# Semaphore waits ahead of the Vector-engine layer-norm statistics in the software-pipelined MLP phase

A Trainium2 kernel in raw Bass, reviewed for correctness before it was run.

## The reference

~~~python
import numpy as np
import jax
import jax.numpy as jnp
def _softmax(x, axis=-1):
    return jax.nn.softmax(x, axis=axis)
def _gelu(x):
    return jax.nn.gelu(x, approximate=True)
def _silu(x):
    return jax.nn.silu(x)
def _sigmoid(x):
    return jax.nn.sigmoid(x)
def _layernorm(x, axis=-1, eps=1e-05):
    m = jnp.mean(x, axis=axis, keepdims=True)
    v = jnp.var(x, axis=axis, keepdims=True)
    return (x - m) / jnp.sqrt(v + eps)
def _scatter_add(tgt, idx, src, axis=0):
    return tgt.at[idx].add(src)
def _segment_sum(src, seg, n):
    return jax.ops.segment_sum(src, seg, n)
kernel_name = 'mk_gnn_ffn_d1_gnn_r8_b5e63f'
def setup_inputs(seed: int=0):
    np.random.seed(seed)
    _w = jnp.asarray
    def _rec_inputs():
        import jax
        import jax.numpy as jnp
        _gk = jax.random.key(seed)
        x = -6.415e-05 + 1 * jax.random.normal(jax.random.fold_in(_gk, 1), (6250, 512), jnp.float32)
        src = jax.random.randint(jax.random.fold_in(_gk, 2), (100000,), 0, 6250, jnp.int32)
        dst = jnp.minimum((6250 * jax.random.uniform(jax.random.fold_in(_gk, 3), (100000,)) ** 2.0).astype(jnp.int32), 49999)
        _o = jnp.argsort(dst, stable=True)
        src = src[_o]
        dst = dst[_o]
        return (x, src, dst)
    x, src, dst = _rec_inputs()
    def _L0_gnn_setup():
        import jax, jax.numpy as jnp
        import numpy as np
        N, E, DM, H, DFF = (2500, 80000, 512, 8, 256)
        DK = DM // H
        def _layernorm(x, g, b, eps=1e-05):
            mu = jnp.mean(x, axis=-1, keepdims=True)
            var = jnp.mean(jnp.square(x - mu), axis=-1, keepdims=True)
            return (x - mu) * jax.lax.rsqrt(var + eps) * g + b
        key = jax.random.key(seed)
        ks = jax.random.split(key, 12)
        s = 0.02
        h = jax.random.normal(ks[0], (N, DM), dtype=jnp.float32)
        src = jax.random.randint(ks[1], (E,), 0, N, dtype=jnp.int32)
        dst = jnp.sort(jax.random.randint(ks[2], (E,), 0, N, dtype=jnp.int32))
        return {'h': h, 'src': src, 'dst': dst, 'Wq': jax.random.normal(ks[3], (DM, DM), dtype=jnp.float32) * s, 'Wk': jax.random.normal(ks[4], (DM, DM), dtype=jnp.float32) * s, 'Wv': jax.random.normal(ks[5], (DM, DM), dtype=jnp.float32) * s, 'Wo': jax.random.normal(ks[6], (DM, DM), dtype=jnp.float32) * s, 'ln1_g': jnp.ones((DM,), jnp.float32), 'ln1_b': jnp.zeros((DM,), jnp.float32), 'ln2_g': jnp.ones((DM,), jnp.float32), 'ln2_b': jnp.zeros((DM,), jnp.float32), 'W1': jax.random.normal(ks[7], (DM, DFF), dtype=jnp.float32) * s, 'b1': jnp.zeros((DFF,), jnp.float32), 'W2': jax.random.normal(ks[8], (DFF, DM), dtype=jnp.float32) * s, 'b2': jnp.zeros((DM,), jnp.float32)}
    _L0_gnn_all = _L0_gnn_setup()
    _L0_gnn_in = {k: v for k, v in _L0_gnn_all.items() if k in ('Wq', 'Wk', 'Wv', 'Wo', 'ln1_g', 'ln1_b', 'ln2_g', 'ln2_b', 'W1', 'b1', 'W2', 'b2')}
    del _L0_gnn_all
    def _L0_ffn_setup():
        import jax, jax.numpy as jnp
        import numpy as np
        MARK_AX = 0
        OPCODE_BASE = 16
        OP_SHL = OPCODE_BASE + 23
        OP_SHR = OPCODE_BASE + 24
        ALU_LO = 64
        ALU_HI = 80
        AX_CARRY_LO = 96
        OUTPUT_LO = 128
        OUTPUT_HI = 144
        B, SEQ, D = (8, 4096, 512)
        key = jax.random.key(seed)
        ks = jax.random.split(key, 6)
        x = jax.random.uniform(ks[0], (B, SEQ, D), dtype=jnp.float32) * 0.4
        mark = (jax.random.uniform(ks[1], (B, SEQ)) < 0.75).astype(jnp.float32)
        op_sel = jax.random.randint(ks[2], (B, SEQ), 0, 3)
        lo = jax.random.randint(ks[3], (B, SEQ), 0, 16)
        hi = jax.random.randint(ks[4], (B, SEQ), 0, 16)
        sa = jax.random.randint(ks[5], (B, SEQ), 0, 16)
        oh = lambda idx: jax.nn.one_hot(idx, 16, dtype=jnp.float32)
        x = x.at[..., MARK_AX].set(mark)
        x = x.at[..., OP_SHL].set((op_sel == 1).astype(jnp.float32))
        x = x.at[..., OP_SHR].set((op_sel == 2).astype(jnp.float32))
        x = x.at[..., ALU_LO:ALU_LO + 16].set(oh(lo))
        x = x.at[..., ALU_HI:ALU_HI + 16].set(oh(hi))
        x = x.at[..., AX_CARRY_LO:AX_CARRY_LO + 16].set(oh(sa))
        return {'x_bd': x}
    _L0_ffn_all = _L0_ffn_setup()
    _L0_ffn_in = {k: v for k, v in _L0_ffn_all.items() if k in ()}
    del _L0_ffn_all
    return {'x': x, 'src': src, 'dst': dst, 'L0_gnn_Wq': _L0_gnn_in['Wq'], 'L0_gnn_Wk': _L0_gnn_in['Wk'], 'L0_gnn_Wv': _L0_gnn_in['Wv'], 'L0_gnn_Wo': _L0_gnn_in['Wo'], 'L0_gnn_ln1_g': _L0_gnn_in['ln1_g'], 'L0_gnn_ln1_b': _L0_gnn_in['ln1_b'], 'L0_gnn_ln2_g': _L0_gnn_in['ln2_g'], 'L0_gnn_ln2_b': _L0_gnn_in['ln2_b'], 'L0_gnn_W1': _L0_gnn_in['W1'], 'L0_gnn_b1': _L0_gnn_in['b1'], 'L0_gnn_W2': _L0_gnn_in['W2'], 'L0_gnn_b2': _L0_gnn_in['b2']}
def reference(x, src, dst, L0_gnn_Wq, L0_gnn_Wk, L0_gnn_Wv, L0_gnn_Wo, L0_gnn_ln1_g, L0_gnn_ln1_b, L0_gnn_ln2_g, L0_gnn_ln2_b, L0_gnn_W1, L0_gnn_b1, L0_gnn_W2, L0_gnn_b2):
    import jax
    import jax.numpy as jnp
    def _L0_gnn_ref(h, src, dst, Wq, Wk, Wv, Wo, ln1_g, ln1_b, ln2_g, ln2_b, W1, b1, W2, b2):
        import jax, jax.numpy as jnp
        import numpy as np
        N, E, DM, H, DFF = (2500, 80000, 512, 8, 256)
        DK = DM // H
        def _layernorm(x, g, b, eps=1e-05):
            mu = jnp.mean(x, axis=-1, keepdims=True)
            var = jnp.mean(jnp.square(x - mu), axis=-1, keepdims=True)
            return (x - mu) * jax.lax.rsqrt(var + eps) * g + b
        n = h.shape[0]
        q = (h @ Wq).reshape(n, H, DK)
        k = (h @ Wk).reshape(n, H, DK)
        v = (h @ Wv).reshape(n, H, DK)
        e = jnp.einsum('ehd,ehd->eh', k[src], q[dst]) / np.sqrt(DK).astype(np.float32)
        m = jax.ops.segment_max(e, dst, num_segments=n)
        ex = jnp.exp(e - m[dst])
        z = jax.ops.segment_sum(ex, dst, num_segments=n)
        attn = ex / z[dst]
        a = jax.ops.segment_sum(attn[:, :, None] * v[src], dst, num_segments=n)
        a = a.reshape(n, DM)
        o = a @ Wo
        x = _layernorm(h + o, ln1_g, ln1_b)
        f = jax.nn.relu(x @ W1 + b1) @ W2 + b2
        return _layernorm(x + f, ln2_g, ln2_b)
    def _L0_ffn_ref(x_bd):
        import jax, jax.numpy as jnp
        import numpy as np
        MARK_AX = 0
        OPCODE_BASE = 16
        OP_SHL = OPCODE_BASE + 23
        OP_SHR = OPCODE_BASE + 24
        ALU_LO = 64
        ALU_HI = 80
        AX_CARRY_LO = 96
        OUTPUT_LO = 128
        OUTPUT_HI = 144
        B, SEQ, D = (8, 4096, 512)
        hot = x_bd > 0.5
        first16 = lambda off: jnp.argmax(hot[..., off:off + 16], axis=-1).astype(jnp.int32)
        lo = first16(ALU_LO)
        hi = first16(ALU_HI)
        sa = first16(AX_CARRY_LO)
        val = lo + 16 * hi
        shl = jnp.left_shift(val, sa) & 255
        shr = jnp.right_shift(val, sa)
        mark = hot[..., MARK_AX]
        is_shl = hot[..., OP_SHL]
        is_shr = jnp.logical_and(hot[..., OP_SHR], jnp.logical_not(is_shl))
        act_shl = jnp.logical_and(mark, is_shl)
        act_shr = jnp.logical_and(mark, is_shr)
        active = jnp.logical_or(act_shl, act_shr)
        res = jnp.where(act_shl, shl, jnp.where(act_shr, shr, 0))
        res = jnp.clip(res, 0, 255)
        rlo = res & 15
        rhi = res >> 4
        amp = 2.0 * active.astype(x_bd.dtype)
        add_lo = amp[..., None] * jax.nn.one_hot(rlo, 16, dtype=x_bd.dtype)
        add_hi = amp[..., None] * jax.nn.one_hot(rhi, 16, dtype=x_bd.dtype)
        out = x_bd.at[..., OUTPUT_LO:OUTPUT_LO + 16].add(add_lo)
        out = out.at[..., OUTPUT_HI:OUTPUT_HI + 16].add(add_hi)
        return out
    x = x + _L0_gnn_ref(_layernorm(x, axis=-1), src, dst, L0_gnn_Wq, L0_gnn_Wk, L0_gnn_Wv, L0_gnn_Wo, L0_gnn_ln1_g, L0_gnn_ln1_b, L0_gnn_ln2_g, L0_gnn_ln2_b, L0_gnn_W1, L0_gnn_b1, L0_gnn_W2, L0_gnn_b2)
    x = x + _L0_ffn_ref(_layernorm(x, axis=-1)[None])[0]
    return x
_drawn_inputs = setup_inputs
def setup_inputs(seed=0):
    import zlib
    import numpy as np
    out = dict(_drawn_inputs(seed))
    spreads = {'L0_gnn_ln1_g': (1.0, 0.2),
     'L0_gnn_ln1_b': (0.0, 0.1),
     'L0_gnn_ln2_g': (1.0, 0.2),
     'L0_gnn_ln2_b': (0.0, 0.1),
     'L0_gnn_b1': (0.0, 0.712),
     'L0_gnn_b2': (0.0, 0.1)}
    factors = {'L0_gnn_Wq': 8.0, 'L0_gnn_Wk': 8.0}
    for name, (base, spread) in spreads.items():
        noise = np.random.default_rng([zlib.crc32(name.encode()), seed]).standard_normal(out[name].shape)
        drawn = base * np.exp(spread * noise) if base else spread * noise
        out[name] = jnp.asarray(drawn.astype(out[name].dtype))
    for name, factor in factors.items():
        out[name] = (out[name] * factor).astype(out[name].dtype)
    return out
~~~

## The kernel before

This version failed with a data race:

~~~text
RaceCondition: Single-core race (core 0)
READ(y) without proper synchronization with prior op WRITE(y) which is DVE instruction #2602, but this READ is only synchronized with DVE instructions through #2601.
Prior Instruction I-5593 : DVE TensorTensor wait:S[h_ready]>=1 out=[dt.float32@y_set:[[512, 128], [1, 512]]] in=[dt.float32@h5_set:[[512, 128], [1, 512]], dt.float32@ps_o_set:[[1024, 128], [1, 512]]] op=AluOpType.add  update:S[y_ready]++1
Current Instruction I-5594 : DVE BNStats out=[dt.float32@st0_set:[[6, 128], [1, 6]]] in=[dt.float32@y_set:[[512, 128], [1, 512]]]  update:S[ln0_stats]++1
~~~

Parts that the change does not touch are left out, as marked.

~~~python
from contextlib import ExitStack
import concourse.bass as bass
from concourse import mybir
from concourse.alu_op_type import AluOpType as ALU
F32, F32R, BF16, I32 = mybir.dt.float32, mybir.dt.float32r, mybir.dt.bfloat16, mybir.dt.int32
ACT = mybir.ActivationFunctionType
X_AXIS = mybir.AxisListType.X
P = 128
NODES, DM, HEADS, DFF, EDGES = 6250, 512, 8, 256, 100000
DK = DM // HEADS
KC = DM // P
FC = DFF // P
NODE_TILES = -(-NODES // P)
HALVES = 2
EDGE_TILE = HALVES * P
EDGE_TILES = -(-EDGES // EDGE_TILE)
RING = 8
STEPS = -(-(EDGE_TILES + NODE_TILES - 1) // RING) * RING
CHUNKS = P // HEADS
CHUNK_STEPS = -(-STEPS // CHUNKS)
SCAN_STEPS = CHUNKS * CHUNK_STEPS
SEQ = CHUNK_STEPS * EDGE_TILE
STEP_BLOCKS = -(-SCAN_STEPS // P)
NOWHERE = 8191
BIG = 1e30
EPS = 1e-5
GATHERS = 4
PRODS = 4
ONEHOTS = 4
LEAD = 2
STATS, MOMENTS = 6, 2
MARK, OP_SHL, OP_SHR, ALU_LO, AX_CARRY_LO, OUTPUT_LO, LANES = 0, 16 + 23, 16 + 24, 64, 96, 128, 16
READ_COLS = ((MARK, 1), (OP_SHL, 2), (ALU_LO, AX_CARRY_LO + LANES - ALU_LO))
U_COLS = sum(width for _, width in READ_COLS)
# ... lines 35 to 61 left out
class Place:
    def __init__(self, nc, ctx):
        self.nc, self.ctx = nc, ctx
    def sb(self, name, shape, dtype=F32):
        return self.ctx.enter_context(self.nc.sbuf_tensor(name, shape, dtype))
    def ps(self, name, shape, dtype=F32):
        return self.ctx.enter_context(self.nc.psum_tensor(name, shape, dtype))
    def sem(self, name):
        return self.ctx.enter_context(self.nc.semaphore(name))
# ... lines 71 to 501 left out
V_AT, V_KEPT_AT = 3, 3
# ... lines 503 to 507 left out
def phase3_softmax(nc, c, flags_dram):
    with ExitStack() as ctx:
# ... lines 510 to 534 left out
        PARTS = 4
# ... lines 536 to 592 left out
            act.wait_ge(starts_in, 16 * HEADS)
            act.activation(top, starts, ACT.Copy, accum_out=crossed[:, 0:1]).then_inc(crossings, 1)
            act.wait_ge(ends_in, 16 * HEADS)
            act.wait_ge(crossings, 1)
            act.activation(top, ends, ACT.Copy, accum_out=crossed[:, 1:2]).then_inc(crossings, 1)
            for n, cols in enumerate(part):
                act.wait_ge(less_max, n + 1)
                act.activation(seq[:, cols], seq[:, cols], ACT.Exp, scale=DK ** -0.5).then_inc(expd, 1)
            for g in range(groups):
                act.wait_ge(back_turned, g + 1)
                act.activation(columns[:, :, 4 * g:4 * g + 4],
                               ps_back[:, g % 2, :, :].rearrange("p q m -> p m q"), ACT.Copy).then_inc(back_kept, 1)
        @block.gpsimd
        def _(pool):
            pool.memset(nodes[:, 3 * SEQ:], 0.0).then_inc(cleared, 1)
            pool.wait_ge(scan_done, at["top"])
            pool.memset(fwd, 0.0).then_inc(cleared, 1)
            pool.memset(nodes[:, 2 * SEQ:3 * SEQ], 0.0).then_inc(cleared, 1)
            pool.wait_ge(less_max, PARTS)
            pool.memset(top, 0.0).then_inc(cleared, 1)
        @block.tensor
        def _(pe):
            for g in range(groups):
                past(pe, sunk, g - 1)
                for q in range(4):
                    end = pe.transpose(ps_t[:, g % 2, q, :], columns[:, :, 4 * g + q], c["ident"][:, :])
                end.then_inc(turned, 1)
            for n in range(2):
                pe.wait_ge(scan_done, at[n])
                for a in range(2):
                    end = pe.transpose(ps_last[:, a, :], last[:, a:a + 1], c["ident"][:, :])
                end.then_inc(last_turned, 1)
                pe.wait_ge(scan_done, at["row", n])
                pe.matmul(ps_carry[:, :], carry_row[:, :], c["ones"][0:1, 0:1], start=True, stop=True).then_inc(carry_turned, 1)
            for g in range(groups):
                pe.wait_ge(expd, (g + 1) * 4 * P * PARTS // SEQ + ((g + 1) * 4 * P * PARTS % SEQ > 0))
                past(pe, back_kept, g - 1)
                for q in range(4):
                    col = (4 * g + q) * P
                    end = pe.transpose(ps_back[:, g % 2, q, :], seq[:, col:col + P], c["ident"][:, :])
                end.then_inc(back_turned, 1)
def phase4_aggregate(nc, c, v_dram):
    with ExitStack() as ctx:
        pl = Place(nc, ctx)
        SUMS = 4
        ring = pl.sb("ring4", [P, RING, HALVES], I32)
        rows = pl.sb("v_rows", [P, GATHERS, HALVES * DM])
        far = pl.sb("far4", [P, HALVES, P])
        onehot = pl.sb("onehot4", [P, ONEHOTS, HALVES, P])
        prod = pl.sb("prod4", [P, 4, HALVES * DM])
        ps_a = pl.ps("ps_a", [P, SUMS, DM])
        ps_z = pl.ps("ps_z", [P, SUMS, DM])[:, :, 0:HEADS]
        z_set, z_added = pl.sem("z_set"), pl.sem("z_added")
        index_ready, gathered = pl.sem("index_ready4"), pl.sems("v_gathered", GATHERS)
        far_ready, onehot_ready, prod_ready, summed, added = [
            pl.sem(n) for n in ("far_ready4", "onehot_ready4", "prod_ready4", "summed", "added")]
        block = ctx.enter_context(nc.Block())
        nodes = c["q"]
        weights = c["edge_heads"].rearrange("p (h s j) -> p j h s", h=HEADS, j=HALVES)
        @block.scalar
        def _(act):
            def turn(t):
                distance, mark = make_onehots(act, c, far, onehot, far_ready, onehot_ready, summed, t, 2)
                distance()
                copy_index(act, c, ring, index_ready, gathered, t)
                mark()
            turns(act, STEPS, RING, 2, turn)
        @block.gpsimd
        def _(pool):
            gather_rows(pool, v_dram, rows, ring, index_ready, prod_ready, gathered)
        @block.vector
        def _(dve):
            dve.memset(c["z"][:, :], 0.0).then_inc(z_set, 1)
            dve.wait_ge(z_set, 1)
            tiles = []
            def turn(t):
                if t.k == 0:
                    tiles.append(node_tiles_of_round(nc, dve, c, t.round, LEAD))
                for s, k, r in t(0):
                    dve.wait_ge(gathered[k % GATHERS], (use_of(k, r, RING, GATHERS) + 1) * 32)
                    past(dve, summed, s - 3)
                    dve.tensor_tensor(prod[:, k % 4, :].rearrange("p (j h d) -> p j h d", d=DK, j=HALVES),
                                      rows[:, k % GATHERS, :].rearrange("p (j h d) -> p j h d", d=DK, j=HALVES),
                                      weights[:, :, :, bass.ds(s, 1)].to_broadcast([P, HALVES, HEADS, DK]),
                                      ALU.mult).then_inc(prod_ready, 1)
                for s, k, r in t(LEAD):
                    tile = tiles[-1][t.k]
                    dve.wait_ge(summed, s + 1)
                    past(dve, added, s)
                    dve.tensor_tensor(nodes[:, bass.ds(tile * DM, DM)], nodes[:, bass.ds(tile * DM, DM)],
                                      ps_a[:, k % SUMS, :], ALU.add).then_inc(added, 1)
                    past(dve, z_added, s)
                    dve.tensor_tensor(c["z"][:, bass.ds(tile * HEADS, HEADS)], c["z"][:, bass.ds(tile * HEADS, HEADS)],
                                      ps_z[:, k % SUMS, :], ALU.add).then_inc(z_added, 1)
            turns(dve, STEPS, RING, LEAD, turn)
        @block.tensor
        def _(pe):
            def turn(t):
                for s, k, r in t(0):
                    pe.wait_ge(onehot_ready, s + 1)
                    pe.wait_ge(prod_ready, s + 1)
                    past(pe, added, s - SUMS + 1)
                    past(pe, z_added, s - SUMS + 1)
                    for j in range(HALVES):
                        pe.matmul(ps_z[:, k % SUMS, :], onehot[:, k % ONEHOTS, j, :],
                                  weights[:, j, :, bass.ds(s, 1)].rearrange("p h s -> p (h s)"), start=j == 0, stop=j == HALVES - 1)
                    for j in range(HALVES):
                        last = pe.matmul(ps_a[:, k % SUMS, :], onehot[:, k % ONEHOTS, j, :],
                                         prod[:, k % 4, j * DM:(j + 1) * DM], start=j == 0, stop=j == HALVES - 1)
                    last.then_inc(summed, 1)
            turns(pe, STEPS, RING, 0, turn)
def phase5_mlp(nc, c, x, wo, w1, w2, b1, rows_dram):
    with ExitStack() as ctx:
        pl = Place(nc, ctx)
        weights = {n: (pl.sb(n + "_high", [P, k, m], F32R), pl.sb(n + "_low", [P, k, m], F32R))
                   for n, k, m in (("wo", KC, DM), ("w1", KC, DFF), ("w2", FC, DM))}
        b1_s = pl.sb("b1_s", [P, FC])
        bc = pl.sb("row_constants", [P, 5, DM])
        xt = pl.sb("xt5", [P, 4, DM])
        a_now = pl.sb("a_now", [P, DM])
        aT_high, aT_low = pl.sb("aT_high", [P, 2, DM], F32R), pl.sb("aT_low", [P, 2, DM], F32R)
        h, y, n1, g1, x1 = [pl.sb(n, [P, DM]) for n in ("h5", "y", "n1", "g1", "x1")]
        x1b = pl.sb("x1b", [P, 2, DM])
        x1T_high, x1T_low = pl.sb("x1T_high", [P, DM], F32R), pl.sb("x1T_low", [P, DM], F32R)
        f1T = pl.sb("f1T", [P, FC * P])
        f1T_high, f1T_low = pl.sb("f1T_high", [P, FC * P], F32R), pl.sb("f1T_low", [P, FC * P], F32R)
        r2, n2, g2, xb, xp, u = [pl.sb(n, [P, DM]) for n in ("r2", "n2", "g2", "xb", "xp", "u")]
        st = [pl.sb(f"st{i}", [P, STATS]) for i in range(3)]
        mo = [pl.sb(f"mo{i}", [P, MOMENTS]) for i in range(3)]
        root = [pl.sb(f"root{i}", [P, 1]) for i in range(3)]
        rs = [pl.sb(f"rs{i}", [P, 2]) for i in range(3)]
        ps_t = pl.ps("ps_aT", [P, DM])
        ps_o = pl.ps("ps_o", [P, 2, DM])
        ps_t1 = pl.ps("ps_x1T", [P, DM])
        ps_f1 = pl.ps("ps_f1", [P, FC * P])
        ps_f2 = pl.ps("ps_f2", [P, DM])
        names = ("a_divided a_turned aT_high_ready aT_low_ready o_done h_ready y_ready n1_ready g1_ready x1_ready x1b_ready "
                 "x1_turned x1T_high_ready x1T_low_ready f1_done f1T_ready f1T_high_ready f1T_low_ready f2_done r_ready "
                 "n2_ready g2_ready xb_ready xp_ready u_ready out_ready u_kept w_staged w_high_ready w_low_ready rows_in z_raised z_inverted").split()
        S = {n: pl.sem(n) for n in names}
        x_in = pl.sems("x_in5", 4)
        w_in = pl.sems("w_in5", 3)
        ln = [{k: pl.sem(f"ln{i}_{k}") for k in ("stats", "moments", "root", "rstd", "shift")} for i in range(3)]
        block = ctx.enter_context(nc.Block())
        nodes, u_cols = c["q"], c["u_cols"]
        @block.sync
        def _(sp):
            stage = xt[:, :, :].rearrange("p a n -> p (a n)")
            sp.dma_start(stage.rearrange("p (c n) -> p c n", c=KC), wo.rearrange("(c p) n -> p c n", p=P)).then_inc(w_in[0], 16)
            for j, row in enumerate(rows_dram):
                sp.dma_start(bc[:, j, :], row.rearrange("(a n) -> a n", a=1).to_broadcast([P, DM])).then_inc(S["rows_in"], 16)
            sp.dma_start(b1_s[:, :], b1).then_inc(S["rows_in"], 16)
            sp.wait_ge(S["w_low_ready"], 1)
            sp.dma_start(stage[:, 0:KC * DFF].rearrange("p (c n) -> p c n", c=KC), w1.rearrange("(c p) n -> p c n", p=P)).then_inc(w_in[1], 16)
            sp.dma_start(stage[:, KC * DFF:].rearrange("p (c n) -> p c n", c=FC), w2.rearrange("(c p) n -> p c n", p=P)).then_inc(w_in[2], 16)
            sp.wait_ge(S["w_low_ready"], 3)
            def turn(t):
                for i, k, r in t(0):
                    past(sp, S["xb_ready"], i - 3)
                    past(sp, S["h_ready"], i - 3)
                    sp.dma_start(xt[:, k, :], x[bass.ds(i * P, P), :]).then_inc(x_in[k], 16)
            turns(sp, NODE_TILES, 4, 0, turn)
        def staged_weights():
            stage = xt[:, :, :].rearrange("p a n -> p (a n)")
            for n, (name, cols) in enumerate((("wo", stage), ("w1", stage[:, 0:KC * DFF]), ("w2", stage[:, KC * DFF:]))):
                high, low = (w[:, :, :].rearrange("p a n -> p (a n)") for w in weights[name])
                yield n, cols, high, low
        @block.vector
        def _(dve):
            for n, cols, high, low in staged_weights():
                dve.wait_ge(S["w_high_ready"], n + 1)
                dve.tensor_tensor(low, cols, high.bitcast(F32), ALU.subtract).then_inc(S["w_low_ready"], 1)
            def statistics(j, i, src):
                past(dve, ln[j]["shift"], i)
                dve.bn_stats(st[j][:, :], src).then_inc(ln[j]["stats"], 1)
            def scale_and_shift(j, i, used):
                dve.wait_ge(ln[j]["root"], i + 1)
                past(dve, used, i)
                dve.reciprocal(rs[j][:, 0:1], root[j][:, :]).then_inc(ln[j]["rstd"], 1)
                dve.wait_ge(ln[j]["rstd"], i + 1)
                dve.scalar_tensor_tensor(rs[j][:, 1:2], mo[j][:, 0:1], -1.0, rs[j][:, 0:1], ALU.mult, ALU.mult).then_inc(ln[j]["shift"], 1)
            def aggregate(j, i):
                dve.wait_ge(ln[j]["stats"], i + 1)
                apart(dve)
                dve.bn_aggr(mo[j][:, :], st[j][:, :]).then_inc(ln[j]["moments"], 1)
            def turn(t):
                for i, k, r in t(2):
                    dve.wait_ge(S["x1T_high_ready"], i + 1)
                    past(dve, S["f1_done"], i)
                    dve.tensor_tensor(x1T_low[:, :], ps_t1[:, :], x1T_high[:, :].bitcast(F32), ALU.subtract).then_inc(S["x1T_low_ready"], 1)
                for i, k, r in t(1):
                    aggregate(0, i)
                for i, k, r in t(3):
                    dve.wait_ge(S["f2_done"], i + 1)
                    dve.wait_ge(S["x1b_ready"], i + 1)
                    past(dve, S["n2_ready"], i)
                    dve.tensor_tensor(r2[:, :], x1b[:, k % 2, :], ps_f2[:, :], ALU.add).then_inc(S["r_ready"], 1)
                for i, k, r in t(1):
                    scale_and_shift(0, i, S["n1_ready"])
                for i, k, r in t(3):
                    statistics(1, i, r2[:, :])
                for i, k, r in t(0):
                    dve.wait_ge(S["aT_high_ready"], i + 1)
                    past(dve, S["o_done"], i - 1)
                    dve.tensor_tensor(aT_low[:, k % 2, :], ps_t[:, :], aT_high[:, k % 2, :].bitcast(F32), ALU.subtract).then_inc(S["aT_low_ready"], 1)
                for i, k, r in t(3):
                    aggregate(1, i)
                for i, k, r in t(1):
                    dve.wait_ge(S["n1_ready"], i + 1)
                    past(dve, S["x1_ready"], i)
                    dve.tensor_tensor(g1[:, :], n1[:, :], bc[:, 0, :], ALU.mult).then_inc(S["g1_ready"], 1)
                for i, k, r in t(4):
                    statistics(2, i, xp[:, :])
                    aggregate(2, i)
                for i, k, r in t(3):
                    scale_and_shift(1, i, S["n2_ready"])
                for i, k, r in t(4):
                    scale_and_shift(2, i, S["u_ready"])
                for i, k, r in t(2):
                    dve.wait_ge(S["f1T_high_ready"], i + 1)
                    past(dve, S["f2_done"], i)
                    dve.tensor_tensor(f1T_low[:, :], f1T[:, :], f1T_high[:, :].bitcast(F32), ALU.subtract).then_inc(S["f1T_low_ready"], 1)
                for i, k, r in t(3):
                    dve.wait_ge(S["n2_ready"], i + 1)
                    past(dve, S["xp_ready"], i)
                    dve.tensor_tensor(g2[:, :], n2[:, :], bc[:, 2, :], ALU.mult).then_inc(S["g2_ready"], 1)
                for i, k, r in t(0):
                    dve.wait_ge(S["o_done"], i + 1)
                    dve.wait_ge(S["h_ready"], i + 1)
                    past(dve, S["n1_ready"], i)
                    dve.tensor_tensor(y[:, :], h[:, :], ps_o[:, k % 2, :], ALU.add).then_inc(S["y_ready"], 1)
                    statistics(0, i, y[:, :])
            dve.tensor_scalar(c["z"][:, :], c["z"][:, :], 1e-30, None, ALU.max).then_inc(S["z_raised"], 1)
            dve.wait_ge(S["z_raised"], 1)
            dve.reciprocal(c["z"][:, :], c["z"][:, :]).then_inc(S["z_inverted"], 1)
            dve.wait_ge(S["rows_in"], 16 * 6)
            turns(dve, NODE_TILES, 4, 4, turn)
        @block.scalar
        def _(act):
            for n, cols, high, low in staged_weights():
                act.wait_ge(w_in[n], 16)
                act.activation(high, cols, ACT.Copy).then_inc(S["w_high_ready"], 1)
            def take_root(j, i):
                act.wait_ge(ln[j]["moments"], i + 1)
                past(act, ln[j]["rstd"], i)
                act.activation(root[j][:, :], mo[j][:, 1:2], ACT.Sqrt, bias=c["eps"][:, :]).then_inc(ln[j]["root"], 1)
            def turn(t):
                for i, k, r in t(1):
                    take_root(0, i)
                for i, k, r in t(0):
                    act.wait_ge(S["a_turned"], i + 1)
                    past(act, S["o_done"], i - 1)
                    act.activation(aT_high[:, k % 2, :], ps_t[:, :], ACT.Copy).then_inc(S["aT_high_ready"], 1)
                for i, k, r in t(1):
                    act.wait_ge(ln[0]["shift"], i + 1)
                    past(act, S["g1_ready"], i)
                    act.activation(n1[:, :], y[:, :], ACT.Identity, bias=rs[0][:, 1:2], scale=rs[0][:, 0:1]).then_inc(S["n1_ready"], 1)
                for i, k, r in t(0):
                    act.wait_ge(x_in[k], (r + 1) * 16)
                    past(act, S["y_ready"], i)
                    act.activation(h[:, :], xt[:, k, :], ACT.Identity, bias=c["ln0"][:, bass.ds(2 * i + 1, 1)],
                                   scale=c["ln0"][:, bass.ds(2 * i, 1)]).then_inc(S["h_ready"], 1)
                for i, k, r in t(2):
                    act.wait_ge(S["f1_done"], i + 1)
                    past(act, S["f1T_low_ready"], i)
                    for f in range(FC):
                        last = act.activation(f1T[:, f * P:(f + 1) * P], ps_f1[:, f * P:(f + 1) * P], ACT.Relu, bias=b1_s[:, f:f + 1])
                    last.then_inc(S["f1T_ready"], 1)
                for i, k, r in t(3):
                    take_root(1, i)
                for i, k, r in t(2):
                    act.wait_ge(S["f1T_ready"], i + 1)
                    past(act, S["f2_done"], i)
                    act.activation(f1T_high[:, :], f1T[:, :], ACT.Copy).then_inc(S["f1T_high_ready"], 1)
                for i, k, r in t(4):
                    take_root(2, i)
                for i, k, r in t(3):
                    act.wait_ge(ln[1]["shift"], i + 1)
                    past(act, S["g2_ready"], i)
                    act.activation(n2[:, :], r2[:, :], ACT.Identity, bias=rs[1][:, 1:2], scale=rs[1][:, 0:1]).then_inc(S["n2_ready"], 1)
                for i, k, r in t(4):
                    act.wait_ge(ln[2]["shift"], i + 1)
                    past(act, S["out_ready"], i)
                    past(act, S["u_kept"], i)
                    act.activation(u[:, :], xp[:, :], ACT.Identity, bias=rs[2][:, 1:2], scale=rs[2][:, 0:1]).then_inc(S["u_ready"], 1)
                for i, k, r in t(1):
                    act.wait_ge(S["x1_turned"], i + 1)
                    past(act, S["f1_done"], i)
                    act.activation(x1T_high[:, :], ps_t1[:, :], ACT.Copy).then_inc(S["x1T_high_ready"], 1)
                for i, k, r in t(4):
                    act.wait_ge(S["u_ready"], i + 1)
                    for n, (first, width) in enumerate(READ_COLS):
                        at = sum(w for _, w in READ_COLS[:n])
                        last = act.activation(u_cols[:, bass.ds(i * U_COLS + at, width)], u[:, first:first + width], ACT.Copy)
                    last.then_inc(S["u_kept"], 1)
            act.wait_ge(S["rows_in"], 16 * 6)
            turns(act, NODE_TILES, 4, 4, turn)
        @block.gpsimd
        def _(pool):
            def turn(t):
                for i, k, r in t(0):
                    past(pool, S["a_turned"], i)
                    pool.tensor_tensor(a_now[:, :].rearrange("p (h d) -> p h d", d=DK),
                                       nodes[:, bass.ds(i * DM, DM)].rearrange("p (h d) -> p h d", d=DK),
                                       c["z"][:, bass.ds(i * HEADS, HEADS)].unsqueeze(2).to_broadcast([P, HEADS, DK]),
                                       ALU.mult).then_inc(S["a_divided"], 1)
                for i, k, r in t(4):
                    pool.wait_ge(S["g2_ready"], i + 1)
                    pool.wait_ge(S["xb_ready"], i + 1)
                    past(pool, S["out_ready"], i)
                    past(pool, S["u_ready"], i)
                    pool.tensor_tensor(xp[:, :], g2[:, :], xb[:, :], ALU.add).then_inc(S["xp_ready"], 1)
                for i, k, r in t(3):
                    pool.wait_ge(x_in[k], (r + 1) * 16)
                    past(pool, S["xp_ready"], i)
                    pool.tensor_tensor(xb[:, :], xt[:, k, :], bc[:, 3, :], ALU.add).then_inc(S["xb_ready"], 1)
                for i, k, r in t(1):
                    pool.wait_ge(S["g1_ready"], i + 1)
                    past(pool, S["x1_turned"], i)
                    past(pool, S["x1b_ready"], i)
                    pool.tensor_tensor(x1[:, :], g1[:, :], bc[:, 1, :], ALU.add).then_inc(S["x1_ready"], 1)
                    pool.wait_ge(S["x1_ready"], i + 1)
                    past(pool, S["r_ready"], i - 1)
                    pool.tensor_tensor(x1b[:, k % 2, :], x1[:, :], bc[:, 4, :], ALU.add).then_inc(S["x1b_ready"], 1)
                for i, k, r in t(4):
                    pool.wait_ge(S["u_ready"], i + 1)
                    pool.tensor_tensor(nodes[:, bass.ds(i * DM, DM)], xp[:, :], u[:, :], ALU.add).then_inc(S["out_ready"], 1)
            pool.wait_ge(S["z_inverted"], 1)
            pool.wait_ge(S["rows_in"], 16 * 6)
            turns(pool, NODE_TILES, 4, 4, turn)
        @block.tensor
        def _(pe):
            def turn(t):
                for i, k, r in t(0):
                    pe.wait_ge(S["a_divided"], i + 1)
                    past(pe, S["aT_low_ready"], i)
                    for n in range(KC):
                        end = pe.transpose(ps_t[:, n * P:(n + 1) * P], a_now[:, n * P:(n + 1) * P], c["ident"][:, :])
                    end.then_inc(S["a_turned"], 1)
                for i, k, r in t(2):
                    pe.wait_ge(S["x1T_low_ready"], i + 1)
                    past(pe, S["f1T_ready"], i)
                    for f in range(FC):
                        end = split_product(pe, ps_f1[:, f * P:(f + 1) * P],
                                            lambda n: weights["w1"][0][:, n, f * P:(f + 1) * P], lambda n: weights["w1"][1][:, n, f * P:(f + 1) * P],
                                            lambda n: x1T_high[:, n * P:(n + 1) * P], lambda n: x1T_low[:, n * P:(n + 1) * P], KC)
                    end.then_inc(S["f1_done"], 1)
                for i, k, r in t(0):
                    pe.wait_ge(S["aT_low_ready"], i + 1)
                    past(pe, S["y_ready"], i - 1)
                    split_product(pe, ps_o[:, k % 2, :],
                                  lambda n: aT_high[:, k % 2, n * P:(n + 1) * P], lambda n: aT_low[:, k % 2, n * P:(n + 1) * P],
                                  lambda n: weights["wo"][0][:, n, :], lambda n: weights["wo"][1][:, n, :], KC).then_inc(S["o_done"], 1)
                for i, k, r in t(1):
                    pe.wait_ge(S["x1_ready"], i + 1)
                    past(pe, S["x1T_low_ready"], i)
                    for n in range(KC):
                        end = pe.transpose(ps_t1[:, n * P:(n + 1) * P], x1[:, n * P:(n + 1) * P], c["ident"][:, :])
                    end.then_inc(S["x1_turned"], 1)
                for i, k, r in t(2):
                    pe.wait_ge(S["f1T_low_ready"], i + 1)
                    past(pe, S["r_ready"], i)
                    split_product(pe, ps_f2[:, :],
                                  lambda n: f1T_high[:, n * P:(n + 1) * P], lambda n: f1T_low[:, n * P:(n + 1) * P],
                                  lambda n: weights["w2"][0][:, n, :], lambda n: weights["w2"][1][:, n, :], FC).then_inc(S["f2_done"], 1)
            pe.wait_ge(S["w_low_ready"], 3)
            turns(pe, NODE_TILES, 4, 4, turn)
def phase6_shift(nc, c, out):
    with ExitStack() as ctx:
        pl = Place(nc, ctx)
        T = NODE_TILES
        G = 3
        hot = pl.sb("hot", [P, T, G, LANES])
        back = pl.sb("back", [P, LANES])
        first = pl.sb("first", [P, T, G])
        found = pl.sb("found", [P, T, G])
        lane = pl.sb("lane", [P, T, G])
        value = pl.sb("value", [P, T])
        value_i = pl.sb("value_i", [P, T], I32)
        by_i = pl.sb("by_i", [P, T], I32)
        left_i = pl.sb("left_i", [P, 2, T], I32)
        shifted = pl.sb("shifted", [P, 2, T])
        op = pl.sb("op", [P, 3, T])
        act_l = pl.sb("act_l", [P, T])
        not_l = pl.sb("not_l", [P, T])
        act_r = pl.sb("act_r", [P, T])
        active = pl.sb("active", [P, T])
        res = pl.sb("res", [P, 2, T])
        sum_i = pl.sb("sum_i", [P, T], I32)
        nib_i = pl.sb("nib_i", [P, 2, T], I32)
        nib = pl.sb("nib", [P, 2, T])
        add = pl.sb("add", [P, T, 2, LANES])
        vec, stored = pl.sem("vector_done6"), pl.sem("stored")
        block = ctx.enter_context(nc.Block())
        u = c["u_cols"].rearrange("p (t u) -> p t u", u=U_COLS)
        nodes = c["q"].rearrange("p (t d) -> p t d", d=DM)
        done = [0]
        @block.vector
        def _(dve):
            def linked(instruction):
                instruction.then_inc(vec, 1)
                done[0] += 1
                dve.wait_ge(vec, done[0])
            lanes = u[:, :, 3:3 + G * LANES].rearrange("p t (g l) -> p t g l", l=LANES)
            linked(dve.tensor_scalar(back[:, :], c["iota"][:, 0:LANES], -float(LANES), None, ALU.add))
            linked(dve.tensor_scalar(hot[:, :, :, :], lanes, 0.5, None, ALU.is_gt))
            flat = hot[:, :, :, :].rearrange("p t g l -> p (t g) l")
            linked(dve.tensor_tensor(flat, flat, back[:, :].unsqueeze(1).to_broadcast([P, T * G, LANES]), ALU.mult))
            linked(dve.tensor_reduce(first[:, :, :].rearrange("p t g -> p (t g)"), flat, axis=X_AXIS, op=ALU.min))
            linked(dve.tensor_scalar(found[:, :, :], first[:, :, :], 0.0, None, ALU.is_lt))
            linked(dve.scalar_tensor_tensor(lane[:, :, :], first[:, :, :], float(LANES), found[:, :, :], ALU.add, ALU.mult))
            linked(dve.scalar_tensor_tensor(value[:, :], lane[:, :, 1], float(LANES), lane[:, :, 0], ALU.mult, ALU.add))
            linked(dve.tensor_copy(value_i[:, :], value[:, :]))
            linked(dve.tensor_copy(by_i[:, :], lane[:, :, 2]))
            linked(dve.tensor_tensor(left_i[:, 0, :], value_i[:, :], by_i[:, :], ALU.logical_shift_left))
            linked(dve.tensor_tensor(left_i[:, 1, :], value_i[:, :], by_i[:, :], ALU.logical_shift_right))
            linked(dve.tensor_scalar(left_i[:, :, :], left_i[:, :, :], 255, None, ALU.bitwise_and))
            linked(dve.tensor_copy(shifted[:, :, :], left_i[:, :, :]))
            for n in range(3):
                linked(dve.tensor_scalar(op[:, n, :], u[:, :, n], 0.5, None, ALU.is_gt))
            linked(dve.tensor_tensor(act_l[:, :], op[:, 0, :], op[:, 1, :], ALU.mult))
            linked(dve.tensor_scalar(not_l[:, :], op[:, 1, :], -1.0, 1.0, ALU.mult, ALU.add))
            linked(dve.tensor_tensor(not_l[:, :], not_l[:, :], op[:, 2, :], ALU.mult))
            linked(dve.tensor_tensor(act_r[:, :], not_l[:, :], op[:, 0, :], ALU.mult))
            linked(dve.tensor_tensor(active[:, :], act_l[:, :], act_r[:, :], ALU.add))
            linked(dve.tensor_scalar(active[:, :], active[:, :], 2.0, None, ALU.mult))
            linked(dve.tensor_tensor(res[:, 0, :], act_l[:, :], shifted[:, 0, :], ALU.mult))
            linked(dve.tensor_tensor(res[:, 1, :], act_r[:, :], shifted[:, 1, :], ALU.mult))
            linked(dve.tensor_tensor(sum_i[:, :], res[:, 0, :], res[:, 1, :], ALU.add))
            linked(dve.tensor_scalar(nib_i[:, 0, :], sum_i[:, :], LANES - 1, None, ALU.bitwise_and))
            linked(dve.tensor_scalar(nib_i[:, 1, :], sum_i[:, :], 4, None, ALU.logical_shift_right))
            linked(dve.tensor_copy(nib[:, :, :], nib_i[:, :, :]))
# ... lines 1025 to 1036 left out
def gnn_kernel(nc, x, edge_table, last_dst, Wq, Wk, Wv, Wo, ln1_g, ln1_b, ln2_g, ln2_b, W1, b1, W2, b2, out):
    k_dram = nc.dram_tensor("k_rows_dram", [NODE_TILES * P, DM], F32).ap()
    v_dram = nc.dram_tensor("v_rows_dram", [NODE_TILES * P, DM], F32).ap()
    hT_dram = nc.dram_tensor("hT_dram", [NODE_TILES * P, 2, DM], F32).ap()
    flags_dram = nc.dram_tensor("flags_dram", [3, STEP_BLOCKS * P, EDGE_TILE], BF16).ap()
    with ExitStack() as ctx:
# ... lines 1043 to 1070 left out
        with nc.sbuf_tensor("u_cols", [P, NODE_TILES * U_COLS], F32) as u_cols:
# ... lines 1072 to 1074 left out
_WEIGHTS = ["Wq", "Wk", "Wv", "Wo", "ln1_g", "ln1_b", "ln2_g", "ln2_b", "W1", "b1", "W2", "b2"]
def kernel(**inputs):
# ... lines 1077 to 1094 left out
    args = {n: nc.dram_tensor(n, a.shape, _mybir.dt.from_np(a.dtype), kind="ExternalInput").ap() for n, a in arrays.items()}
    args["out"] = nc.dram_tensor("out", x.shape, _mybir.dt.float32, kind="ExternalOutput").ap()
# ... lines 1097 to 1100 left out
~~~

## The change

Phase 5 pipelines node tiles over five engines, with up to four steps of lag between stages. The change orders each of the three `bn_stats` calls after the instruction that produces its input: `r2` and `y` from the Vector engine, and `xp` from GpSimd. It does so by waiting on the ready semaphores those producers already raise. No arithmetic, buffer or stage order changes.

~~~diff
--- before.py
+++ after.py
@@ -789,8 +789,9 @@
                     dve.tensor_tensor(r2[:, :], x1b[:, k % 2, :], ps_f2[:, :], ALU.add).then_inc(S["r_ready"], 1)
                 for i, k, r in t(1):
                     scale_and_shift(0, i, S["n1_ready"])
                 for i, k, r in t(3):
+                    dve.wait_ge(S["r_ready"], i + 1)
                     statistics(1, i, r2[:, :])
                 for i, k, r in t(0):
                     dve.wait_ge(S["aT_high_ready"], i + 1)
                     past(dve, S["o_done"], i - 1)
@@ -801,8 +802,9 @@
                     dve.wait_ge(S["n1_ready"], i + 1)
                     past(dve, S["x1_ready"], i)
                     dve.tensor_tensor(g1[:, :], n1[:, :], bc[:, 0, :], ALU.mult).then_inc(S["g1_ready"], 1)
                 for i, k, r in t(4):
+                    dve.wait_ge(S["xp_ready"], i + 1)
                     statistics(2, i, xp[:, :])
                     aggregate(2, i)
                 for i, k, r in t(3):
                     scale_and_shift(1, i, S["n2_ready"])
@@ -820,8 +822,9 @@
                     dve.wait_ge(S["o_done"], i + 1)
                     dve.wait_ge(S["h_ready"], i + 1)
                     past(dve, S["n1_ready"], i)
                     dve.tensor_tensor(y[:, :], h[:, :], ps_o[:, k % 2, :], ALU.add).then_inc(S["y_ready"], 1)
+                    dve.wait_ge(S["y_ready"], i + 1)
                     statistics(0, i, y[:, :])
             dve.tensor_scalar(c["z"][:, :], c["z"][:, :], 1e-30, None, ALU.max).then_inc(S["z_raised"], 1)
             dve.wait_ge(S["z_raised"], 1)
             dve.reciprocal(c["z"][:, :], c["z"][:, :]).then_inc(S["z_inverted"], 1)
~~~

## The check

The check is the build for the chip, then a run in the instruction-level simulator with its race detector on. The run must end, and the outputs must be finite and agree with the reference within bounds. The ways it can end:

A. it passes
B. a data race: two accesses to the same memory (SBUF, PSUM or DRAM) that nothing orders, a PSUM bank conflict among them
C. a semaphore race: a wait that different increments can meet, or an increment or clear that is not ordered with a wait and can change what the wait sees
D. deadlock or hang: instructions wait on each other for ever, whether the build finds the cycle, the simulator stops, or the run times out
E. NaN or inf turns up in an output or on the way
F. wrong values: finite, but they differ from the reference by more than the check allows
G. a read of memory that was never written or still holds another tile's data, or an access out of bounds
H. the build refuses the kernel: no space, an operand or instruction that the hardware rules do not allow, or a check of the builder such as low-precision accumulation
I. the chip stops the program with an error

## The review, before the run

**Reported race.** `y` is written by `tensor_tensor(y...)` and read next by `bn_stats` on the same engine. The Trainium skill's page "VectorE: DVE Perf Modes" states that the pipeline flush does not make a same-engine read-after-write safe, so a semaphore is needed. `dve.wait_ge(S["y_ready"], i + 1)` now stands between the two. `y_ready` has one increment per tile, so i+1 names tile i.

**Siblings.** `r2` had the same shape and now waits `r_ready >= i+1`. `xp` is written by GpSimd, and the Vector engine had only seen `xp_ready >= i` through the `g2` stage. The new wait asks for i+1. It also orders two later reads of `xp`: ScalarE's `u`, through `ln[2]["shift"]`, and GpSimd's `nodes` write, through `u_ready`.

**Deadlock at tick T.** The risky new wait is `xp_ready >= T-3`.
- GpSimd's `xp` for tile T-4 needs `g2_ready >= T-3` (Vector, tick T-1), `xb_ready >= T-3` (GpSimd, tick T-1), `out_ready >= T-4` and `u_ready >= T-4` (both tick T-1). Nothing from tick T blocks it.
- Vector `x1T_low`, `aggregate(0)` and `r2` need only tick T-1. `scale_and_shift(0)` needs ScalarE's first root, and `aT_low` needs `aT_high`, which follows that root.
- `g1` needs `n1`. Root 1 follows `aggregate(1)`, and root 2 follows `aggregate(2)`. `f1T_low`, `g2` and `y` come after.
- GpSimd `x1b` for T-1 needs `r_ready >= T-2`, which this tick's `r2` supplies.

That order respects every engine's program order. The two other new waits follow their own producers, so no cycle appears. Prologue and epilogue skip the same tiles on all engines.

**Remaining same-engine reads after writes.**
- `st` to `bn_aggr` waits `stats`.
- `mo` to the shift goes through `root`, since ScalarE waited on `moments`.
- `rs[:,0:1]` to the shift waits `rstd`.
- `f1T` to `f1T_high` waits `f1T_ready`; `u` to `u_cols` waits `u_ready`.
- `x1` to `x1b` waits `x1_ready`; `xb` to `xp` waits `xb_ready`.
- `c["z"]` waits `z_raised`.

**Buffer reuse.**
- `y`: `past(n1_ready, i)` covers ScalarE. The previous `bn_stats` is covered by `aggregate(0)` in the same tick.
- `r2`: `past(n2_ready, i)`, and `aggregate(1)` of the previous tick.
- `xp`: `out_ready`, and `u_ready`, which implies the statistics have finished.
- `st`/`mo`: `past(ln[j]["shift"], i)` implies that the root and the shift of tile i-1 are done.
- `rs`: `n1_ready`, `n2_ready`, `u_ready`.
- Two-slot `aT` and `x1b`: `o_done >= i-1` and `r_ready >= i-1` free the slot of tile i-2.
- `xt`: four slots, freed by `xb_ready` and `h_ready` at i-3. Each slot has its own `x_in`, so no DMA runs ahead of a waiter.

**PSUM.** `ps_t` and `ps_t1` are read by ScalarE, then by Vector behind the high-part semaphore. They are rewritten only past the low-part semaphore. `ps_o` alternates banks and waits `y_ready >= i-1`. `ps_f1` waits `f1T_ready`, and `ps_f2` waits `r_ready`. The two groups in `ps_f1` run one after the other, so the second start loses no open sum.

**Counts.** `rows_in` gets five rows plus `b1`, that is 96, and is waited only at 96. `w_low_ready` reaches 3 before `xt` is reused. The layer-norm semaphores rise once per tile, 49 in all.

**Build and numerics.** The new waits use the form `i + 1`, already used at the same lags. `bn_stats` covers 512 columns into six. The residual, bias and layer-norm algebra matches the reference. A zero `z` is raised to 1e-30 against a zero sum, so no NaN arises. The 0.5 thresholds in phase 6 could flip a lane on rounding, but the high/low split products keep near-fp32 accuracy.

**Least trust.** Phase 5 beyond its first tile, and phase 6 after it, lie past the point where the earlier run stopped. `turns`, `apart` and part of phase 6 are not shown.

Chances: A 0.78, B 0.08, C 0.01, D 0.03, E 0.02, F 0.05, G 0.01, H 0.01, I 0.01.

Forecast: A

## The result

The version passed the check.

## Why

The failing run and this one differ by three waits on the Vector engine, and the earlier report fits that difference.

**`y`.** The report shows `wait:S[h_ready]>=1`. The code waits `dve.wait_ge(S["h_ready"], i + 1)`, so i is 0: the run stopped at the first tile. The add that writes `y` is #2602, and the read was synchronized only through #2601. The `past(dve, ln[j]["shift"], i)` inside `statistics` looks back to older tiles and cannot cover this add. The line `dve.wait_ge(S["y_ready"], i + 1)` now does. `y_ready` rises once per tile, so i+1 names tile i exactly. A wait for i would already be met by earlier tiles and would leave the race in place (not run).

**`xp`.** GpSimd writes it and the Vector engine reads it. Before the change the latest Vector wait on `xp_ready` was `past(dve, S["xp_ready"], i)` in the `g2` stage, which guards the write of `g2` and does not cover this tile's `xp`. With `dve.wait_ge(S["xp_ready"], i + 1)`, ScalarE's read of `xp` is ordered as well, since it follows `ln[2]["shift"]`. Without that wait the statistics could read an older tile's sum or unwritten bytes, and the detector should report it (not run, because the earlier run ended before this stage).

**No cycle through the `xp` wait.** Take tick T, reading `t(n)` as tile T-n.
- On the Vector engine the statistics of tile T-4 come before the `g2` multiply of tile T-3.
- GpSimd's `xp` for T-4 needs the `g2` of T-4, which the Vector engine issued in tick T-1.
- The `a_now` multiply ahead of it on GpSimd needs `a_turned` of tile T-1, which PE raises in its tick T-1.

The other waits of that `xp` add (`xb_ready`, and `out_ready` and `u_ready` of the tile before) are also met from tick T-1. So the producer needs nothing that the Vector engine issues after this wait. Asking for i+2 would make the Vector engine wait for an `xp` whose `g2` it issues later in the same tick, which is a deadlock (not run). The run that ended shows that `i + 1` does not deadlock.

**`r2`.** In the steady state `scale_and_shift(0, ...)` lies between the write and the statistics. It waits on `rstd`, raised by a Vector instruction issued after the `r2` add. If a wait on a later Vector instruction covers the earlier ones, as "through #2601" suggests, that already ordered `r2`. In the last ticks `t(1)` is empty. With 49 tiles (0 to 48) those are ticks 50 and 51, tiles 47 and 48, and no other Vector instruction stands between write and read. There `dve.wait_ge(S["r_ready"], i + 1)` carries the order.

**The rest of the phase.** Slot reuse in `xt`, `aT_high`, `x1b` and `ps_o`, and the values through phase 6, held in this run, which ended clean and agreed with the reference within the bounds.

The evidence does not separate the three waits. Only the lack of order on `y` was reported. That the `xp` and `r2` waits are needed follows from the code. `turns`, `past` and `apart` are known only by their use, so the tick counts rest on the natural reading of their arguments.

## On a chip

No chip run is shown. The Trainium skill's page "ScalarE: Activation LUTs" gives `Sqrt` a loose table budget (65536 ULP, with 58 measured in [1,2)), while phase 6 thresholds layer-normed values at 0.5, so a lane near that line could flip if the chip's root differs from the simulator's. How the simulator evaluates `Sqrt` is not shown.

## The review in hindsight

The forecast was right. Two steps decided it: matching `i + 1` to a semaphore that rises once per tile, and following the `xp` wait back to work from tick T-1, which ruled out a cycle through GpSimd.

Two steps were loose. "`r2` had the same shape" is not exact. `y` is read by the very next Vector instruction, while `scale_and_shift(0, i, S["n1_ready"])` and its `rstd` wait lie between the write and read of `r2` in every tick where `t(1)` yields a tile. The gap is bare only in the last ticks. Reading the turn in order would have shown this.

The deadlock trace also said "Nothing from tick T blocks it" after listing only the waits of the `xp` add itself. GpSimd's `a_now` multiply runs first in the same tick and waits `a_turned`. That wait is met from PE's tick T-1, so the conclusion stands, but the step was skipped.

The 0.08 kept for another data race was reasonable, since the earlier run had stopped at the first tile, where the Vector engine had reached nothing later in the phase.

## What to carry to other kernels

When a race is reported on one producer and reader, look at every other call of the same helper: here `statistics` had three inputs, and the run stopped at the first one it reached. As the Trainium skill's page "VectorE: DVE Perf Modes" states, program order on the Vector engine does not make a read after a write safe, so check for each such pair that some wait or explicit drain between them cannot pass before the write of its own trip has finished. For every added wait, follow the producer's whole queue up to that instruction, and check the first and last ticks of a pipeline separately, because a wait that happened to cover a pair may vanish when a stage is empty.
